# A change to a kernel

A Trainium2 kernel in raw Bass. Each change is traced through the code before it is run; then its result is given, and at the end why.

## The inputs

From the reference program:

~~~python
kernel_name = 'mk_perceiver_d2_seqx_r8_8bb12e'
~~~

The reference program's inputs, by name, type and shape:

~~~text
x: float32 [2, 128, 256]
ctx_512: float32 [2, 2048, 64]
L0_xattn_Wq: float32 [256, 256]
L0_xattn_Wkv_expand: float32 [512, 64]
L0_xattn_Wout: float32 [256, 256]
L0_attn_W_qkvz: float32 [12288, 256]
L0_attn_W_ba: float32 [64, 256]
L0_attn_conv_w: float32 [8192, 4]
L0_attn_dt_bias: float32 [32]
L0_attn_A_log: float32 [32]
L0_attn_norm_w: float32 [128]
L0_attn_W_out: float32 [256, 4096]
L0_ffn_w1: float32 [1024, 256]
L0_ffn_w2: float32 [256, 1024]
L1_xattn_Wq: float32 [2048, 256]
L1_xattn_w_kc_q: float32 [16, 128, 192]
L1_xattn_w_kc_kv: float32 [16, 128, 64]
L1_xattn_W_qr: float32 [16, 192, 64]
L1_xattn_W_kr: float32 [16, 64, 64]
L1_xattn_Wo: float32 [256, 2048]
L1_attn_W_kv_down: float32 [256, 64]
L1_attn_W_k_nope: float32 [64, 512]
L1_attn_W_k_rope: float32 [64, 256]
L1_attn_W_v: float32 [64, 512]
L1_attn_W_q_down: float32 [256, 192]
L1_attn_W_q_nope: float32 [192, 2048]
L1_attn_W_q_rope: float32 [192, 1024]
L1_attn_W_o: float32 [2048, 256]
L1_ffn_Wg: float32 [8, 256]
L1_ffn_W1: float32 [896, 256]
L1_ffn_W2: float32 [256, 896]
L1_ffn_W3: float32 [896, 256]
L1_ffn_A1: float32 [8, 32, 256]
L1_ffn_B1: float32 [8, 896, 32]
L1_ffn_A2: float32 [8, 32, 896]
L1_ffn_B2: float32 [8, 256, 32]
L1_ffn_A3: float32 [8, 32, 256]
L1_ffn_B3: float32 [8, 896, 32]
~~~

## The kernel

This version passes the check below. Parts that the changes do not touch are left out, as marked.

~~~python
from contextlib import ExitStack
import concourse.bass as bass
from concourse import mybir
F32 = mybir.dt.float32
BF16 = mybir.dt.bfloat16
U32 = mybir.dt.uint32
ALU = mybir.AluOpType
ACT = mybir.ActivationFunctionType
AX = mybir.AxisListType.X
P = 128
B = 2
D = 256
DC = D // P
TOK = B * P
CTX = 2048
LAT = 64
# ... lines 17 to 25 left out
X_H, X_K, X_CQ, X_R = 16, 128, 192, 64
XQ = X_CQ // 2
KT = CTX // P
# ... lines 29 to 47 left out
        self.eng, self.sem, self.n, self.at, self.per = eng, sem, 0, None, 0
# ... lines 49 to 52 left out
    def enter(self, i, first, per):
        self.at, self.per, self.start = i, per, self.n
        self.n -= first * per
        self.shift = first * per
    def leave(self, turns):
        used = self.n + self.shift - self.start
        assert used == self.per, used
        self.n, self.at = self.start + self.per * turns, None
def build(nc, a, upto=6):
    ctx = ExitStack()
    def sem(name):
        return ctx.enter_context(nc.semaphore(name))
    def sb(name, shape, dt=F32):
        return ctx.enter_context(nc.sbuf_tensor(name, shape, dt))
    with ctx:
        bk = [ctx.enter_context(nc.psum_tensor(f"bank{i}", [P, 512], F32))[:] for i in range(4)]
        scores = ctx.enter_context(nc.psum_tensor("scores", [P, 4, 512], F32))
        bk += [scores[:, i, :] for i in range(4)]
        X = sb("X", [P, B, D])
        cst = sb("cst", [P, C_ALL])
        xn = sb("xn", [P, B, D])
        xnT = sb("xnT", [P, DC, TOK])
# ... lines 75 to 80 left out
        ident = cst[:, C_ID:C_ID + P]
        env = dict(locals())
# ... lines 83 to 107 left out
            nc.gpsimd.tensor_tensor(rstd[:], veps[:], mhalf[:, 0:B], ALU.pow).then_inc(s["ln_rstd"], 1)
# ... lines 109 to 118 left out
        env.update(ln_vector=ln_vector, ln_gpsimd=ln_gpsimd, ln_tensor=ln_tensor, ln_scalar=ln_scalar, turned=turned)
        kept, bc = ctx.enter_context(ExitStack()), ctx.enter_context(ExitStack())
        def sb_kept(name, shape, dt=F32):
            return kept.enter_context(nc.sbuf_tensor(name, shape, dt))
        def sb_bc(name, shape, dt=F32):
            return bc.enter_context(nc.sbuf_tensor(name, shape, dt))
        env["w_d"] = early_d(a, sb_kept, sb_bc, sem, nc, env["pool_link"])
# ... lines 126 to 140 left out
            def _(sp):
                sp.dma_start(X[:], a["x"].rearrange("b t d -> t b d")).then_inc(s["x_in"], 16)
                sp.dma_start(cst[:, 0:C_LV], a["cst"][:, 0:C_LV]).then_inc(s["cst_in"], 16)
                sp.wait_ge(s["x_in"], 16)
                sp.wait_ge(s["cst_in"], 16)
            @block.vector
            def _(dve):
                dve.memset(ones[:], 1.0)
                dve.memset(mhalf[:], -0.5)
# ... lines 150 to 161 left out
                    def _(dve):
                        for used in env["used"]:
                            dve.sem_clear(used)
        with nc.Block() as block:
            @block.sync
            def _(sp):
                sp.dma_start(a["out"].rearrange("b t d -> t b d"), X[:]).then_inc(s["out_done"], 16)
                sp.wait_ge(s["out_done"], 16)
def stage_a(nc, a, env, own):
    X, xnT, bk, ident, cst, s = (env[k] for k in ("X", "xnT", "bk", "ident", "cst", "s"))
    link = env["dve_link"]
    def sb(name, shape, dt=F32):
        return own.enter_context(nc.sbuf_tensor("a_" + name, shape, dt))
    def sem(name):
        env["used"].append(own.enter_context(nc.semaphore("a_" + name)))
        return env["used"][-1]
# ... lines 178 to 180 left out
    wkv = sb("wkv", [LAT, 2 * D])
    wo = sb("wo", [P, DC, D])
# ... lines 183 to 187 left out
    S = sb("S", [P, B, 4, 4, P])
    nmax = sb("nmax", [P, B, 4, 4])
    sums = sb("sums", [P, B, 4, 4])
    rec = sb("rec", [P, B, 4, 4])
    PT = sb("PT", [P, B, 4, 4, P])
# ... lines 193 to 195 left out
    sc_mm, sc_masked, nmax_done, exp_done, tr_mm, tr_cp = (sem(n) for n in "sc_mm sc_masked nmax_done exp_done tr_mm tr_cp".split())
    rec_done, pv_mm, o_cp, ot_mm, ot_cp, y_mm = (sem(n) for n in "rec_done pv_mm o_cp ot_mm ot_cp y_mm".split())
    with nc.Block() as block:
        @block.sync
        def _(sp):
            for t, d in ((ctxT, "a_ctxT"), (wq, "a_wq"), (wkv, "a_wkv"), (wo, "a_wo")):
                sp.dma_start(t[:], a[d]).then_inc(loads, 16)
            env["prefetch"](sp, "a")
        @block.gpsimd
        def _(pool):
            pool.memset(wq_pad[:], 0.0).then_inc(padded, 1)
            pool.memset(wk_pad[:], 0.0).then_inc(padded, 1)
            env["ln_gpsimd"](0)
            pool.wait_ge(padded, 2)
            pool.wait_ge(loads, 64)
            pool.tensor_copy(wk_pad[:, :, 0:A_HD], wkv[:, 0:D].rearrange("p (h e) -> p h e", h=A_H)).then_inc(padded, 1)
            for c in range(DC):
                pool.tensor_copy(wq_pad[:, c, :, 0:A_HD],
                                 wq[:, c, :].rearrange("p (h e) -> p h e", h=A_H)).then_inc(padded, 1)
# ... lines 215 to 317 left out
        wo=[sb(f"b_wo{x}", [P, RATIO, D]) for x in range(2)], wba=sb("b_wba", [P, DC, 2 * G_V]),
        dtb=sb("b_dtb", [P, G_V]), alog=sb("b_alog", [P, G_V]), normw=sb("b_normw", [P, 1]),
        w_in=sem("b_w_in"), small_in=sem("b_small_in"), slab_in=[sem(f"b_slab_in{x}") for x in range(2)],
# ... lines 321 to 332 left out
def stage_b(nc, a, env, own):
    X, xnT, bk, ident, cst, s, mhalf, ones = (env[k] for k in ("X", "xnT", "bk", "ident", "cst", "s", "mhalf", "ones"))
    vlink, plink, alink = env["dve_link"], env["pool_link"], env["act_link"]
# ... lines 336 to 340 left out
    def sb(name, shape, dt=F32):
        return own.enter_context(nc.sbuf_tensor("b_" + name, shape, dt))
    def two(name, shape):
        return [sb(f"{name}{x}", shape) for x in range(2)]
    def sem(name):
        env["used"].append(own.enter_context(nc.semaphore("b_" + name)))
        return env["used"][-1]
    w = env["w_b"]
    slab, wz, wo, wba, dtb, alog, normw = w["slab"], w["wz"], w["wo"], w["wba"], w["dtb"], w["alog"], w["normw"]
    w_in, small_in, slab_in, wz_in, wo_in = w["w_in"], w["small_in"], w["slab_in"], w["wz_in"], w["wo_in"]
# ... lines 351 to 364 left out
    r2, vi = sb("r2", [P, 2, B]), sb("vi", [P, 2, B])
    rqs, rq2 = sb("rqs", [P, 2, B]), sb("rq2", [P, 2, B])
    nb = sb("nb", [P, 2, B, RATIO])
    so, hv, hr, hsc = two("so", [P, 4]), two("hv", [P, 4]), two("hr", [P, 4]), two("hsc", [P, 4])
# ... lines 369 to 388 left out
    with nc.Block() as block:
# ... lines 390 to 437 left out
            def body(i, more):
                if more:
                    for x in range(2):
                        pool.wait_ge(y_mm, 12 * i + 2 * LAST - 1 + x)
                        pool.tensor_tensor(T[x][:], I4[:], I4[:], ALU.mult).then_inc(t_reset, 1)
                    norm(i + 1)
                else:
                    env["w_d"]["rotate_latents"]()
                for x in range(2):
                    pool.wait_ge(h_var, 2 * i + x + 1)
                    pool.tensor_tensor(hr[x][:], hv[x][:], mhalf[:, 0:4], ALU.pow).then_inc(h_pow, 1)
# ... lines 449 to 466 left out
            def project(i, x, chunks=range(4)):
                if 0 in chunks:
                    pe.wait_ge(slab_in[x], 16 * i + 16)
                    if x or not isinstance(i, int) or i > 0:
                        pe.wait_ge(pads_cp, 2 * i + x)
                for ch in chunks:
                    for c in range(DC):
                        last = pe.matmul(PJ[ch // 2][:, ch % 2 * TOK:(ch % 2 + 1) * TOK],
                                         slab[x][:, (c * 4 + ch) * P:(c * 4 + ch + 1) * P], xnT[:, c, :],
                                         start=(c == 0), stop=(c == DC - 1))
                if 3 in chunks:
                    last.then_inc(proj_mm, 1)
# ... lines 479 to 738 left out
        def _(dve):
# ... lines 740 to 795 left out
            def keys(i):
# ... lines 797 to 828 left out
            def body(i, more):
# ... lines 830 to 884 left out
def stage_c(nc, a, env, own):
    X, bk, cst, s, xn, mhalf, ones = (env[k] for k in ("X", "bk", "cst", "s", "xn", "mhalf", "ones"))
    link, alink, plink = env["dve_link"], env["act_link"], env["pool_link"]
    FC = C_IN // P
    def sb(name, shape, dt=F32):
        return own.enter_context(nc.sbuf_tensor("c_" + name, shape, dt))
    def sem(name):
        env["used"].append(own.enter_context(nc.semaphore("c_" + name)))
        return env["used"][-1]
    w, w_in = env["w_c"]["w"], env["w_c"]["w_in"]
# ... lines 895 to 903 left out
    xq_done, tr_mm, tr_cp, h_mm, h_done, f_done, y_mm, idb = (sem(n) for n in "xq_done tr_mm tr_cp h_mm h_done f_done y_mm idb".split())
    TOT = [bk[1][:, 0:1], bk[7][:, 0:1]]
    with nc.Block() as block:
        @block.gpsimd
        def _(pool):
            env["ln_gpsimd"](2)
            pool.wait_ge(ss_done, 1)
            pool.tensor_tensor(rn[:, 0, :], ssg[:, 0, :], mhalf[:, 0:B], ALU.pow).then_inc(rn_done, 1)
            for b in range(B):
                pool.wait_ge(ss_done, b + 2)
                pool.tensor_tensor(rn[:, 1, b:b + 1], ssg[:, 1, b:b + 1], mhalf[:, 0:1], ALU.pow).then_inc(rn_done, 1)
        @block.scalar
        def _(act):
# ... lines 917 to 936 left out
        def _(pe):
# ... lines 938 to 956 left out
            for n in range(2):
# ... lines 958 to 961 left out
                last.then_inc(tr_mm, 1)
# ... lines 963 to 968 left out
            last.then_inc(y_mm, 1)
        @block.vector
        def _(dve):
            dve.tensor_copy(identb[:], cst[:, C_ID:C_ID + P]).then_inc(idb, 1)
            env["ln_vector"](2)
            def quantise(k, src, n, first, end, turn):
# ... lines 975 to 977 left out
                dve.wait_ge(rn_done, turn)
                for b in range(first, end):
                    link(dve.tensor_scalar(xs[:, b, 0:n], src[:, b, :], rn[:, k, b:b + 1], float(n) ** 0.5, ALU.mult, ALU.mult))
                link(dve.tensor_reduce(am[:, k, bs], xs[:, bs, 0:n], AX, ALU.max, apply_absolute_value=True))
                link(dve.tensor_scalar(am[:, k, bs], am[:, k, bs], 1e-5, None, ALU.max))
                link(dve.reciprocal(sc[:, k, bs], am[:, k, bs]))
                link(dve.tensor_scalar(sc[:, k, bs], sc[:, k, bs], 127.0, None, ALU.mult))
                for b in range(first, end):
                    link(dve.tensor_scalar(xr[:, b, 0:n], xs[:, b, 0:n], sc[:, k, b:b + 1], ROUND, ALU.mult, ALU.add))
                    link(dve.tensor_scalar(xr[:, b, 0:n], xr[:, b, 0:n], -ROUND, 127.0, ALU.add, ALU.min))
                    dve.tensor_scalar(xq[:, b, 0:n], xr[:, b, 0:n], -128.0, None, ALU.max).then_inc(xq_done, 1)
            def product_scale(k):
                dve.tensor_scalar(f[:, k, :], am[:, k, :], wmean[:, k:k + 1], 1.0 / 127.0, ALU.mult, ALU.mult).then_inc(f_done, 1)
            def quantise_weights(k):
                dve.wait_ge(tot_mm, k + 1)
                link(dve.tensor_scalar(wmean[:, k:k + 1], TOT[k], 1.0 / (C_IN * D), 1e-5, ALU.mult, ALU.max))
                link(dve.reciprocal(wscale[:, k:k + 1], wmean[:, k:k + 1]))
                link(dve.tensor_scalar(wr[k][:], w[k][:], wscale[:, k:k + 1], ROUND, ALU.mult, ALU.add))
                link(dve.tensor_scalar(wr[k][:], wr[k][:], -ROUND, 1.0, ALU.add, ALU.min))
                dve.tensor_scalar(wq[k][:], wr[k][:], -1.0, None, ALU.max).then_inc(wq_done, 1)
            quantise_weights(0)
            quantise(0, xn, D, 0, B, 1)
            product_scale(0)
            quantise_weights(1)
            for b in range(B):
                quantise(1, H, C_IN, b, b + 1, b + 2)
            product_scale(1)
            dve.wait_ge(f_done, 2)
            dve.wait_ge(y_mm, 1)
            for b in range(B):
# ... lines 1008 to 1358 stand in the diff
        wkvd=sb("e_wkvd", [P, DC, LAT]), wqd=sb("e_wqd", [P, DC, E_QR]),
        wkn=sb("e_wkn", [LAT, E_KV * E_NOPE]), wv=sb("e_wv", [LAT, E_KV * E_V]),
        wkr=sb("e_wkr", [LAT, E_KV, 2, 2, E_ROPE]),
        wqn=sb("e_wqn", [QH, 2, E_H * E_NOPE]),
        wqr=sb("e_wqr", [QH, 2, 2, E_H, E_ROPE]),
        wo=sb("e_wo", [P, E_H, D]), w_in=sem("e_w_in"), loads=5 + 2 * 3 + 2 * 3 + 1)
    def load(sp):
        for t, d in ((w["wkvd"], "e_wkvd"), (w["wqd"], "e_wqd"), (w["wkn"], "e_wkn"), (w["wv"], "e_wv"), (w["wqn"], "e_wqn")):
            sp.dma_start(t[:], a[d]).then_inc(w["w_in"], 16)
        kr = a["e_wkr"].rearrange("l (n e) -> l n e", n=E_KV)
        for twice in range(2):
            sp.dma_start(w["wkr"][:, :, 0, twice, :], kr).then_inc(w["w_in"], 16)
            for half in range(2):
                sp.dma_start(w["wkr"][:, :, 1, twice, half * RH:(half + 1) * RH], kr[:, :, (1 - half) * RH:(2 - half) * RH]).then_inc(w["w_in"], 16)
        for c in range(2):
            qr = a["e_wqr"][:, c, :].rearrange("p (h e) -> p h e", h=E_H)
            sp.dma_start(w["wqr"][:, c, 0], qr).then_inc(w["w_in"], 16)
            for half in range(2):
                sp.dma_start(w["wqr"][:, c, 1, :, half * RH:(half + 1) * RH], qr[:, :, (1 - half) * RH:(2 - half) * RH]).then_inc(w["w_in"], 16)
        sp.dma_start(w["wo"][:], a["e_wo"]).then_inc(w["w_in"], 16)
    w["load"] = load
    return w
def stage_e(nc, a, env, own):
    X, xnT, bk, ident, cst, s = (env[k] for k in ("X", "xnT", "bk", "ident", "cst", "s"))
    link = env["dve_link"]
    QH, RH = E_QR // 2, E_ROPE // 2
    NP = E_REP // 2
    def sb(name, shape, dt=F32):
        return own.enter_context(nc.sbuf_tensor("e_" + name, shape, dt))
    def two(name, shape):
        return [sb(f"{name}{x}", shape) for x in range(2)]
    def sem(name):
        env["used"].append(own.enter_context(nc.semaphore("e_" + name)))
        return env["used"][-1]
    w = env["w_e"]
    wkvd, wqd, wkn, wv, wkr, wqn, wqr, wo, w_in = w["wkvd"], w["wqd"], w["wkn"], w["wv"], w["wkr"], w["wqn"], w["wqr"], w["wo"], w["w_in"]
# ... lines 1395 to 1399 left out
    r1, r2 = sb("r1", [P, TOK]), sb("r2", [P, TOK])
    S, PT, oT = (two(n, [P, E_REP, P]) for n in ("S", "PT", "oT"))
    nmax, sums, rec = (two(n, [P, E_REP]) for n in ("nmax", "sums", "rec"))
    (kz, c_mm, c_cp, v_mm, v_cp, kn_mm, kr_mm, qn_mm, qr_mm, kn_cp, kr_cp, qn_cp, qr_cp, sc_mm, masked, nmax_done, exp_done,
     rec_done, norm_done, tr_mm, tr_cp, pv_mm, pv_cp, y_mm, x_acc) = (sem(n) for n in (
# ... lines 1405 to 1407 left out
    scale = (E_NOPE + E_ROPE) ** -0.5
    with nc.Block() as block:
        @block.sync
        def _(sp):
            env["prefetch"](sp, "e")
        @block.gpsimd
        def _(pool):
            env["ln_gpsimd"](4)
            for x in range(2):
                for hh in range(2):
                    pool.memset(krT[hh][x][:], 0.0).then_inc(kz, 1)
        @block.tensor
        def _(pe):
# ... lines 1421 to 1433 left out
            def project(n):
# ... lines 1435 to 1463 left out
            for n in range(E_KV):
# ... lines 1465 to 1470 left out
                for b in range(B):
                    if n:
                        pe.wait_ge(pv_cp, B * (n - 1) + b + 1)
                    tok = slice(b * P, (b + 1) * P)
# ... lines 1475 to 1498 left out
        def _(act):
# ... lines 1500 to 1516 left out
            for n in range(E_KV):
                for b in range(B):
                    act.wait_ge(nmax_done, B * n + b + 1)
                    for j in range(E_REP):
                        last = act.activation(S[b][:, j, :], S[b][:, j, :], ACT.Exp, bias=nmax[b][:, j:j + 1],
                                              accum_out=sums[b][:, j:j + 1])
# ... lines 1523 to 1531 left out
        def _(dve):
# ... lines 1533 to 1596 left out
def stage_f(nc, a, env, own):
    X, xnT, bk, ident, cst, s = (env[k] for k in ("X", "xnT", "bk", "ident", "cst", "s"))
    link = env["dve_link"]
# ... lines 1600 to 1602 left out
    def sb(name, shape, dt=F32):
        return own.enter_context(nc.sbuf_tensor("f_" + name, shape, dt))
    def sem(name):
        env["used"].append(own.enter_context(nc.semaphore("f_" + name)))
        return env["used"][-1]
    w = env["w_f"]
    wg, w1, w3, a1, a3, b1, b3, w2, a2, b2, w_in = w["wg"], w["w1"], w["w3"], w["a1"], w["a3"], w["b1"], w["b3"], w["w2"], w["a2"], w["b2"], w["w_in"]
    nm, sums, rs = sb("nm", [P, B]), sb("sums", [P, B]), sb("rs", [P, B])
# ... lines 1611 to 1621 left out
     rw_done, rw_mm, rw_cp, x2_done, x2s_done, a2_mm, a2_done, ams_done, y_mm) = (sem(n) for n in (
         "lg_mm nm_done ex_done mk_done mt_mm mt_cp a_mm am_done base_mm base_cp x1_mm x3_mm h1_done h3_done g_done gated "
         "rw_done rw_mm rw_cp x2_done x2s_done a2_mm a2_done ams_done y_mm").split())
# ... lines 1625 to 1629 left out
        def _(pool):
            env["ln_gpsimd"](5)
# ... lines 1632 to 1784 left out
    for half in range(2):
# ... lines 1786 to 1859 left out
~~~

## The check

Each version is built for the chip and then run in the instruction-level simulator with its race detector on. The run must end, and the outputs must be finite and agree with the reference within bounds. A version can fail by a data race, a semaphore race, a deadlock, NaN or inf, wrong values, a read of memory that it has not written, or a refusal by the build. The simulator fills memory that was never written with NaN and refuses most reads of bytes that still belong to an earlier tile. The race detector takes semaphore waits and drains, with what follows from them, as order. Queue order serves between TensorE's matmuls and transposes, except in the row-tile case below; on another engine it does not order a compute instruction's write after an earlier compute instruction's read, whatever the distance. It also counts as data races, when nothing orders them, two engines on one PSUM bank and 32-partition quadrant, reads included; two matmuls from different row tiles of one tiling mode into one bank and quadrant; and two Pool instructions in which different Q7 cores both read or both write the same 16 partitions, the cores being counted from each operand's start partition. A wait on an engine's compute instruction covers its earlier compute instructions. Most reads of SBUF or PSUM bytes last written under another tensor's name are refused, padding included.

## Change 1, to the kernel above

~~~diff
--- before.py
+++ after.py
@@ -1008,351 +1008,351 @@
                 link(dve.scalar_tensor_tensor(X[:, b, :], bk[6][:, b * D:(b + 1) * D], f[:, 1, b:b + 1], X[:, b, :], ALU.mult, ALU.add))
 def early_d(a, sb, sb_bc, sem, nc, link):
     w = dict(
-        KV=sb("d_KV", [P, KT, B, 2, LAT]), w128=[sb(f"d_w128{x}", [P, DC * X_K + X_CQ]) for x in range(2)],
-        w64=[sb(f"d_w64{x}", [X_R, X_CQ + LAT]) for x in range(2)], raw=sb_bc("d_raw", [P, KT, B, LAT]),
+        KV=sb("d_KV", [P, KT, B, LAT + 1]), w128=[sb(f"d_w128{x}", [P, DC * X_K + X_CQ]) for x in range(4)],
+        w64=[sb(f"d_w64{x}", [X_R, X_CQ + LAT]) for x in range(4)], raw=sb_bc("d_raw", [P, KT, B, LAT]),
         swapped=sb_bc("d_swapped", [P, KT, B, LAT]), rope=sb_bc("d_rope", [P, 2, KT, LAT]),
-        raw_in=sem("d_raw_in"), rope_in=sem("d_rope_in"), kv_done=sem("d_kv_done"), w_in=[sem(f"d_w_in{x}") for x in range(2)])
+        raw_in=sem("d_raw_in"), rope_in=sem("d_rope_in"), kv_one=sem("d_kv_one"), kv_done=sem("d_kv_done"),
+        w_in=[sem(f"d_w_in{x}") for x in range(4)])
     def load(sp):
         sp.dma_start(w["raw"][:], a["d_ctx"]).then_inc(w["raw_in"], 16)
         sp.dma_start(w["rope"][:], a["rope"]).then_inc(w["rope_in"], 16)
-        for x in range(2):
+        for x in range(4):
             sp.dma_start(w["w128"][x][:], a["d_w128"][x]).then_inc(w["w_in"][x], 16)
             sp.dma_start(w["w64"][x][:], a["d_w64"][x]).then_inc(w["w_in"][x], 16)
     def rotate_latents():
         HL = LAT // 2
         cos, sin = (w["rope"][:, k].unsqueeze(2).to_broadcast([P, KT, B, LAT]) for k in range(2))
+        nc.gpsimd.memset(w["KV"][:, :, :, LAT:LAT + 1], 1.0).then_inc(w["kv_one"], 1)
         nc.gpsimd.wait_ge(w["raw_in"], 16)
         nc.gpsimd.wait_ge(w["rope_in"], 16)
         nc.gpsimd.tensor_tensor(w["swapped"][:, :, :, 0:HL], w["raw"][:, :, :, HL:LAT], sin[:, :, :, 0:HL], ALU.mult)
         link(nc.gpsimd.tensor_tensor(w["swapped"][:, :, :, HL:LAT], w["raw"][:, :, :, 0:HL], sin[:, :, :, HL:LAT], ALU.mult))
         link(nc.gpsimd.tensor_tensor(w["raw"][:], w["raw"][:], cos, ALU.mult))
-        twice = [w[name][:].rearrange("p t b d -> p (t b) d").unsqueeze(2).to_broadcast([P, KT * B, 2, LAT]) for name in ("raw", "swapped")]
-        nc.gpsimd.tensor_tensor(w["KV"][:].rearrange("p t b h d -> p (t b) h d"), *twice, ALU.add).then_inc(w["kv_done"], 1)
+        nc.gpsimd.wait_ge(w["kv_one"], 1)
+        nc.gpsimd.tensor_tensor(w["KV"][:, :, :, 0:LAT], w["raw"][:], w["swapped"][:], ALU.add).then_inc(w["kv_done"], 1)
     w.update(load=load, rotate_latents=rotate_latents)
     return w
 def stage_d(nc, a, env, own):
     X, xnT, bk, ident, cst, s, scores = (env[k] for k in ("X", "xnT", "bk", "ident", "cst", "s", "scores"))
-    link, alink = env["dve_link"], env["act_link"]
-    HP = X_H // 2
-    KG = KT // 4
+    link = env["dve_link"]
+    G = X_H // 2
+    STEPS = G * B * 4
+    AHEAD = 10
+    ROWS = LAT + 1
     def sb(name, shape, dt=F32):
         return own.enter_context(nc.sbuf_tensor("d_" + name, shape, dt))
-    def two(name, shape, dt=F32):
-        return [sb(f"{name}{x}", shape, dt) for x in range(2)]
+    def several(name, n, shape):
+        return [sb(f"{name}{x}", shape) for x in range(n)]
     def sem(name):
         env["used"].append(own.enter_context(nc.semaphore("d_" + name)))
         return env["used"][-1]
     KV, w128, w64, w_in = env["w_d"]["KV"], env["w_d"]["w128"], env["w_d"]["w64"], env["w_d"]["w_in"]
-    KHM = two("KHM", [P, CTX], BF16)
-    KLH = two("KLH", [P, CTX], BF16)
-    kh, km, kr = two("kh", [P, 512], BF16), two("km", [P, 512], BF16), two("kr", [P, 512])
-    qh, wc = sb("qh", [P, TOK]), sb("wc", [XQ, 2, P])
-    r1, r2, qr = sb("r1", [XQ, 2, TOK]), sb("r2", [XQ, 2, TOK]), sb("qr", [XQ, 2, TOK])
-    QHH, QMM, QHL = two("QHH", [P, TOK], BF16), two("QMM", [P, TOK], BF16), two("QHL", [P, TOK], BF16)
-    qres = sb("qres", [P, TOK])
-    Pr = two("Pr", [P, CTX])
-    Pt = [sb(f"Pt{g}", [P, 4, P]) for g in range(KG)]
-    nm2, negm, sums, rc = sb("nm2", [P, B, 2]), sb("negm", [P, B]), sb("sums", [P, B]), sb("rc", [P, B])
+    KM = sb("KM", [P, CTX])
+    KA = several("KA", B, [ROWS, CTX])
+    QA, QM = several("QA", 3, [ROWS, B, TOK]), several("QM", 3, [P, TOK])
+    qh, wc = several("qh", 2, [P, TOK]), several("wc", 2, [XQ, 2, LAT])
+    r1, r2, qr = (several(n, 2, [XQ, 2, TOK]) for n in ("r1", "r2", "qr"))
+    PT = several("PT", 2, [P, 4, TOK])
+    nm, negm = sb("nm", [P, 2, B, 2, 4]), sb("negm", [P, 2, B * 2])
+    rec = sb("rec", [P, B, 2])
     ctxc = sb("ctxc", [P, B, X_H * LAT])
     wkv, wo = sb("wkv", [X_K, X_H, LAT]), sb("wo", [P, X_H, D])
-    ccT, wlo = two("ccT", [P, TOK]), sb("wlo", [P, HP, D])
-    tail_in = sem("tail_in")
-    (kvt_mm, kh_done, kr_done, k_high, km_done, k_done, qh_done, f1_mm, f1_cp, f2_mm, rope_done, f3_mm, q_done, sc_mm, max_done, exp_done, rc_done, tr_mm,
-     tr_act, tr_dve, pv_mm, ev_done) = (sem(n) for n in (
-         "kvt_mm kh_done kr_done k_high km_done k_done qh_done f1_mm f1_cp f2_mm rope_done f3_mm q_done sc_mm max_done exp_done rc_done tr_mm "
-         "tr_act tr_dve pv_mm ev_done").split())
-    KB = [bk[0], bk[1], bk[2]]
-    TP, CT, FB = [bk[0], bk[1]], bk[2], bk[3]
-    def pairs(eng, body):
-        body(0, True, False)
-        with eng.Fori(1, HP - 1) as p:
-            body(p, False, False)
-        body(HP - 1, False, True)
+    ccT, wlo = sb("ccT", [P, G, TOK]), sb("wlo", [P, G, D])
+    (tail_in, ka_in, ones_set, kt_mm, kt_cp, f1_mm, f1_cp, f2_mm, rope_mul, rope_done, f3_mm, q_done, mx_mm, mx_done,
+     negm_done, row_mm, row_cp, st_mm, exp_done, pv_mm, rec_done, ev_done, w_mm, w_cp, ct_mm, ct_cp, y_mm) = (sem(n) for n in (
+         "tail_in ka_in ones_set kt_mm kt_cp f1_mm f1_cp f2_mm rope_mul rope_done f3_mm q_done mx_mm mx_done "
+         "negm_done row_mm row_cp st_mm exp_done pv_mm rec_done ev_done w_mm w_cp ct_mm ct_cp y_mm").split())
+    MX, PV, FB = [bk[0], bk[1]], bk[2], bk[3]
+    KB = [bk[4], bk[5], bk[6], bk[0]]
+    ST = [scores[:, 0:2, :].rearrange("p g k -> p (g k)"), scores[:, 2:4, :].rearrange("p g k -> p (g k)")]
+    Y = [bk[4], bk[5]]
+    def front_bank(h):
+        return PV if h in (1, 3) else FB
+    def front_at(n):
+        g, k = n // 8 + 2, n % 8
+        return (2 * g + k // 3, k % 3) if g < G and k < 6 else None
+    def fold_at(n):
+        return {47 + k: k for k in range(7)}.get(n, 7 if n == 55 else None)
+    def turn_at(n):
+        return n - 56 if 56 <= n < 63 else None
     with nc.Block() as block:
         @block.sync
         def _(sp):
+            sp.wait_ge(kt_cp, 4)
+            for b in range(B):
+                sp.dma_start(KA[b][0:LAT, :], KM[b * LAT:(b + 1) * LAT, :]).then_inc(ka_in, 16)
+            def next_weights(h):
+                sp.wait_ge(f2_mm, h - 3)
+                sp.dma_start(w128[h % 4][:], a["d_w128"][h]).then_inc(w_in[h % 4], 16)
+                sp.dma_start(w64[h % 4][:], a["d_w64"][h]).then_inc(w_in[h % 4], 16)
+            for h in range(4, 8):
+                next_weights(h)
             sp.dma_start(wo[:], a["d_wo"]).then_inc(tail_in, 16)
             sp.dma_start(wkv[:], a["d_wkv"]).then_inc(tail_in, 16)
             env["prefetch"](sp, "d")
-            with sp.Fori(0, HP - 1) as p:
-                for x in range(2):
-                    sp.wait_ge(f2_mm, 2 * p + x + 1)
-                    sp.dma_start(w128[x][:], a["d_w128"][bass.ds(2 * p + 2 + x, 1)].rearrange("h p n -> (h p) n")).then_inc(w_in[x], 16)
-                    sp.dma_start(w64[x][:], a["d_w64"][bass.ds(2 * p + 2 + x, 1)].rearrange("h p n -> (h p) n")).then_inc(w_in[x], 16)
+            for h in range(8, X_H):
+                next_weights(h)
         @block.gpsimd
         def _(pool):
+            for b in range(B):
+                pool.memset(KA[b][LAT:ROWS, :], 1.0).then_inc(ones_set, 1)
             env["ln_gpsimd"](3)
+            for h in range(X_H):
+                x = h % 2
+                pool.wait_ge(rope_mul, h + 1)
+                if h >= 2:
+                    pool.wait_ge(f3_mm, h - 1)
+                pool.tensor_tensor(qr[x][:], r1[x][:], r2[x][:], ALU.add).then_inc(rope_done, 1)
         @block.tensor
         def _(pe):
-            def turn_keys(k):
-                if k >= 3:
-                    pe.wait_ge(kr_done, k - 2)
-                    pe.wait_ge(kh_done, k - 2)
+            pe.wait_ge(env["w_d"]["kv_done"], 1)
+            for k in range(4):
                 for j in range(4):
-                    last = pe.transpose(KB[k % 3][:, j * P:(j + 1) * P],
-                                        KV[:, 4 * (k % 4) + j, k // 4].rearrange("p h d -> p (h d)"), ident)
-                last.then_inc(kvt_mm, 1)
-            pe.wait_ge(env["w_d"]["kv_done"], 1)
-            for k in range(3):
-                turn_keys(k)
+                    last = pe.transpose(KB[k][:, j * P:(j + 1) * P], KV[:, 4 * k + j, :, 0:LAT], ident)
+                last.then_inc(kt_mm, 1)
             env["ln_tensor"](3)
             pe.wait_ge(s["ln_xT"], env["turned"](3))
-            def front1(p, x):
-                h = 2 * p + x
-                pe.wait_ge(w_in[x], 32 * p + 32)
-                pe.wait_ge(q_done, h)
+            def front1(h):
+                x, bank = h % 4, front_bank(h)
+                pe.wait_ge(w_in[x], 32 * (h // 4) + 32)
+                if h >= 4:
+                    pe.wait_ge(q_done, h)
+                elif h >= 2:
+                    pe.wait_ge(q_done, h - 1)
                 for c in range(DC):
-                    pe.matmul(FB[:, 0:TOK], w128[x][:, c * X_K:(c + 1) * X_K], xnT[:, c, :], start=(c == 0), stop=(c == DC - 1))
+                    pe.matmul(bank[:, 0:TOK], w128[x][:, c * X_K:(c + 1) * X_K], xnT[:, c, :], start=(c == 0), stop=(c == DC - 1))
                 for half in range(2):
-                    last = pe.matmul(FB[0:XQ, TOK + half * P:TOK + (half + 1) * P].rearrange("p (b d) -> p b d", b=B),
-                                     w64[x][:, half * XQ:(half + 1) * XQ],
-                                     w64[x][:, X_CQ:].unsqueeze(1).to_broadcast([X_R, B, LAT]), start=True, stop=True)
+                    last = pe.matmul(bank[0:XQ, TOK + half * LAT:TOK + (half + 1) * LAT], w64[x][:, half * XQ:(half + 1) * XQ],
+                                     w64[x][:, X_CQ:], start=True, stop=True)
                 last.then_inc(f1_mm, 1)
-            def front2(p, x):
-                pe.wait_ge(f1_cp, 2 * p + x + 1)
+            def front2(h):
+                x, bank = h % 4, front_bank(h)
+                pe.wait_ge(f1_cp, h + 1)
                 for half in range(2):
-                    last = pe.matmul(FB[0:XQ, half * TOK:(half + 1) * TOK], w128[x][:, DC * X_K + half * XQ:DC * X_K + (half + 1) * XQ],
-                                     qh[:], start=True, stop=True)
+                    last = pe.matmul(bank[0:XQ, half * TOK:(half + 1) * TOK], w128[x][:, DC * X_K + half * XQ:DC * X_K + (half + 1) * XQ],
+                                     qh[h % 2][:], start=True, stop=True)
                 last.then_inc(f2_mm, 1)
-            def front3(p, x):
-                pe.wait_ge(rope_done, 2 * p + x + 1)
+            def front3(h):
+                x, bank = h % 2, front_bank(h)
+                pe.wait_ge(rope_done, h + 1)
                 for half in range(2):
-                    last = pe.matmul(FB[:, 0:TOK], wc[:, half, :], qr[:, half, :], start=(half == 0), stop=(half == 1))
+                    pe.matmul(bank[0:LAT, 0:TOK], wc[x][:, half, :], qr[x][:, half, :], start=(half == 0), stop=(half == 1))
+                for half in range(2):
+                    last = pe.matmul(bank[LAT:P, 0:P], wc[x][:, half, :], qr[x][:, half, P:TOK], start=(half == 0), stop=(half == 1))
                 last.then_inc(f3_mm, 1)
-            def turn(m, b, g):
-                if g >= 2:
-                    pe.wait_ge(tr_act, 2 * m + g - 1)
-                elif not (isinstance(m, int) and m == 0):
-                    pe.wait_ge(tr_dve, 2 * m + g - 1)
+            def front(h, part):
+                (front1, front2, front3)[part](h)
+            def maxima(m):
+                g, hh, c = m // 8, m % 8 // 4, m % 4
+                keys, q = slice(c * 512, (c + 1) * 512), slice(hh * P, (hh + 1) * P)
+                pe.wait_ge(q_done, 2 * g + hh + 1)
+                if m:
+                    pe.wait_ge(mx_done, 2 * m - 1)
+                pe.matmul(MX[0], QA[g % 3][0:LAT, 0, q], KM[0:LAT, keys], start=True, stop=True).then_inc(mx_mm, 1)
+                if m:
+                    pe.wait_ge(mx_done, 2 * m)
+                pe.matmul(MX[1], QM[g % 3][LAT:P, q], KM[LAT:P, keys], start=True, stop=True).then_inc(mx_mm, 1)
+            def rows(g):
+                pe.wait_ge(negm_done, g + 1)
+                pe.wait_ge(q_done, min(2 * g + 4, X_H))
+                if g == G - 1:
+                    pe.wait_ge(w_cp, 7)
+                for k in range(2 * B):
+                    last = pe.matmul(FB[LAT:ROWS, k * P:(k + 1) * P], negm[:, g % 2, k:k + 1], ident, start=True, stop=True)
+                last.then_inc(row_mm, 1)
+            def score(n):
+                g, b, t = n // 8, n // 4 % 2, n % 4
+                if n == 0:
+                    pe.wait_ge(ka_in, 16 * B)
+                    pe.wait_ge(ones_set, B)
+                if n % 8 == 0:
+                    pe.wait_ge(row_cp, g + 1)
+                if n >= 2:
+                    pe.wait_ge(exp_done, n - 1)
                 for j in range(4):
-                    at = (4 * g + j) * P
-                    last = pe.transpose(TP[g % 2][:, j * P:(j + 1) * P], Pr[b][:, at:at + P], ident)
-                last.then_inc(tr_mm, 1)
-            def weigh(m, b):
-                pe.wait_ge(ev_done, m)
-                for g in range(KG):
-                    pe.wait_ge(tr_act if g < 2 else tr_dve, 2 * m + g % 2 + 1)
-                    for j in range(4):
-                        t = 4 * g + j
-                        last = pe.matmul(CT[:, 0:LAT], Pt[g][:, j, :], KV[:, t, b, 0, :], start=(t == 0), stop=(t == KT - 1))
-                last.then_inc(pv_mm, 1)
-            front1(0, 0)
-            turn_keys(3)
-            front2(0, 0)
-            turn_keys(4)
-            front3(0, 0)
-            turn_keys(5)
-            def body(p, first, last_pair):
-                for x in range(2):
-                    for b in range(B):
-                        n = 4 * p + 2 * x + b
-                        nxt = (p, 1) if x == 0 else (p + 1, 0)
-                        more = not (last_pair and x == 1)
-                        pe.wait_ge(q_done, 2 * p + x + 1)
-                        pe.wait_ge(exp_done, n)
-                        before = not (first and x == 0 and b == 0)
-                        if first and x == 0 and b == 1:
-                            pe.wait_ge(kr_done, 2 * KG)
-                        if before:
-                            turn(n - 1, 1 - b, 0)
-                            turn(n - 1, 1 - b, 1)
-                        if first and x == 0:
-                            pe.wait_ge(k_done, KG * (b + 1))
-                        tok = slice(b * P, (b + 1) * P)
-                        for g in range(KG):
-                            keys = slice(g * 512, (g + 1) * 512)
-                            pe.matmul(scores[:, g, :], QHH[x][:, tok], KHM[b][:, keys], start=True, stop=False)
-                            pe.matmul(scores[:, g, :], QMM[x][:, tok], KHM[b][:, keys], start=False, stop=False)
-                            pe.matmul(scores[:, g, :], QHL[x][:, tok], KLH[b][:, keys], start=False, stop=True).then_inc(sc_mm, 1)
-                        if first and x == 0 and b == 0:
-                            turn_keys(6)
-                            turn_keys(7)
-                        if before:
-                            turn(n - 1, 1 - b, 2)
-                            turn(n - 1, 1 - b, 3)
-                        if more and b == 0:
-                            front1(*nxt)
-                        if more and b == 1:
-                            front3(*nxt)
-                        if before:
-                            weigh(n - 1, 1 - b)
-                        if more and b == 0:
-                            front2(*nxt)
-            pairs(pe, body)
-            pe.wait_ge(exp_done, 4 * HP)
-            for g in range(KG):
-                turn(4 * HP - 1, 1, g)
-            weigh(4 * HP - 1, 1)
+                    key = (4 * t + j) * P
+                    last = pe.matmul(ST[n % 2][:, j * TOK:(j + 1) * TOK], KA[b][:, key:key + P], QA[g % 3][:, b, :], start=True, stop=True)
+                last.then_inc(st_mm, 1)
+            def weigh(n):
+                g, b, t = n // 8, n // 4 % 2, n % 4
+                pe.wait_ge(exp_done, n + 1)
+                if t == 0 and n:
+                    pe.wait_ge(ev_done, n // 4)
+                for j in range(4):
+                    for hh in range(2):
+                        last = pe.matmul(PV[:, hh * ROWS:(hh + 1) * ROWS], PT[n % 2][:, j, hh * P:(hh + 1) * P], KV[:, 4 * t + j, b, :],
+                                         start=(t + j + hh == 0), stop=(t == 3 and j == 3), skip_group_check=True)
+                if t == 3:
+                    last.then_inc(pv_mm, 1)
+            def fold(k):
+                if k == 0:
+                    pe.wait_ge(tail_in, 32)
+                    pe.wait_ge(row_cp, G - 1)
+                elif k == 7:
+                    pe.wait_ge(row_cp, G)
+                else:
+                    pe.wait_ge(w_cp, k)
+                for hh in range(2):
+                    last = pe.matmul(FB[hh * LAT:(hh + 1) * LAT, 0:D], wkv[:, 2 * k + hh, :], wo[:, 2 * k + hh, :], start=True, stop=True)
+                last.then_inc(w_mm, 1)
+            def turn(k):
+                pe.wait_ge(ev_done, 2 * k + 2)
+                if k:
+                    pe.wait_ge(ct_cp, k)
+                else:
+                    pe.wait_ge(w_cp, G)
+                for b in range(B):
+                    last = pe.transpose(FB[:, b * P:(b + 1) * P], ctxc[:, b, k * P:(k + 1) * P], ident)
+                last.then_inc(ct_mm, 1)
+            def project(k):
+                for b in range(B):
+                    last = pe.matmul(Y[b][:, 0:D], ccT[:, k, b * P:(b + 1) * P], wlo[:, k, :], start=(k == 0), stop=(k == G - 1))
+                if k == G - 1:
+                    last.then_inc(y_mm, 1)
+            pe.wait_ge(kt_cp, 4)
+            front1(0)
+            front1(1)
+            front2(0)
+            front2(1)
+            front3(0)
+            maxima(0)
+            front3(1)
+            front1(2)
+            maxima(1)
+            front1(3)
+            front2(2)
+            maxima(2)
+            front2(3)
+            maxima(3)
+            front3(2)
+            maxima(4)
+            front3(3)
+            for m in range(5, 8):
+                maxima(m)
+            maxima(8)
+            rows(0)
+            maxima(9)
+            score(0)
+            for n in range(STEPS):
+                if n + AHEAD < 8 * G:
+                    maxima(n + AHEAD)
+                if front_at(n):
+                    front(*front_at(n))
+                if fold_at(n) is not None:
+                    fold(fold_at(n))
+                if n % 8 == 6 and n // 8 + 1 < G:
+                    rows(n // 8 + 1)
+                if turn_at(n) is not None:
+                    turn(turn_at(n))
+                if n + 1 < STEPS:
+                    score(n + 1)
+                weigh(n)
+            pe.wait_ge(ct_cp, G - 1)
+            for k in range(4):
+                project(k)
+            turn(G - 1)
+            for k in range(4, G - 1):
+                project(k)
+            pe.wait_ge(ct_cp, G)
+            project(G - 1)
         @block.scalar
         def _(act):
-            def split_keys(k):
-                b, keys, bank = k // 4, slice(k % 4 * 512, (k % 4 + 1) * 512), KB[k % 3]
-                act.wait_ge(kvt_mm, k + 1)
-                if k >= 2:
-                    act.wait_ge(kr_done, k - 1)
-                act.copy(kh[k % 2][:], bank).then_inc(kh_done, 1)
-                act.wait_ge(kh_done, k + 1)
-                act.copy(KHM[b][0:LAT, keys], kh[k % 2][0:LAT, :])
-                act.copy(KLH[b][LAT:P, keys], kh[k % 2][LAT:P, :]).then_inc(k_high, 1)
-            split_keys(0)
-            split_keys(1)
-            split_keys(2)
             env["ln_scalar"](3)
-            def front1(p, x):
-                act.wait_ge(f1_mm, 2 * p + x + 1)
-                act.copy(qh[:], FB[:, 0:TOK])
-                act.copy(wc[:].rearrange("p f d -> p (f d)"), FB[0:XQ, TOK:2 * TOK]).then_inc(f1_cp, 1)
-            def front3(p, x):
-                act.wait_ge(f3_mm, 2 * p + x + 1)
-                act.copy(QHL[x][0:LAT, :], FB[0:LAT, 0:TOK])
-                act.copy(QHH[x][:], FB[:, 0:TOK]).then_inc(qh_done, 1)
-            def keep(m, h, b):
-                act.wait_ge(rc_done, m + 1)
-                act.wait_ge(pv_mm, m + 1)
-                at = slice(h * LAT, (h + 1) * LAT) if isinstance(h, int) else bass.ds(h * LAT, LAT)
-                act.activation(ctxc[:, b, at], CT[:, 0:LAT], ACT.Copy, scale=rc[:, b:b + 1]).then_inc(ev_done, 1)
-            def turn(m):
-                for g in range(2):
-                    act.wait_ge(tr_mm, 4 * m + g + 1)
-                    act.copy(Pt[g][:].rearrange("p j q -> p (j q)"), TP[g]).then_inc(tr_act, 1)
-            front1(0, 0)
-            split_keys(3)
-            front3(0, 0)
-            split_keys(4)
-            split_keys(5)
-            def body(p, first, last_pair):
-                for x in range(2):
-                    for b in range(B):
-                        n = 4 * p + 2 * x + b
-                        nxt = (p, 1) if x == 0 else (p + 1, 0)
-                        more = not (last_pair and x == 1)
-                        if not (first and x == 0 and b == 0):
-                            turn(n - 1)
-                        if first and x == 0 and b == 0:
-                            split_keys(6)
-                            split_keys(7)
-                        if more:
-                            (front1 if b == 0 else front3)(*nxt)
-                        act.wait_ge(max_done, n + 1)
-                        act.activation(Pr[b][:], scores[:].rearrange("p g k -> p (g k)"), ACT.Exp, bias=negm[:, b:b + 1],
-                                       accum_out=sums[:, b:b + 1]).then_inc(exp_done, 1)
-                        if not (first and x == 0 and b == 0):
-                            keep(n - 1, 2 * p + x - (b == 0), 1 - b)
-            pairs(act, body)
-            turn(4 * HP - 1)
-            keep(4 * HP - 1, X_H - 1, 1)
+            def front1(h):
+                x, bank = h % 2, front_bank(h)
+                act.wait_ge(f1_mm, h + 1)
+                act.copy(qh[x][:], bank[:, 0:TOK])
+                act.copy(wc[x][:].rearrange("p f d -> p (f d)"), bank[0:XQ, TOK:TOK + 2 * LAT]).then_inc(f1_cp, 1)
+            def front3(h):
+                g, hh, bank = h // 2, h % 2, front_bank(h)
+                q = slice(hh * P, (hh + 1) * P)
+                act.wait_ge(f3_mm, h + 1)
+                act.copy(QA[g % 3][0:LAT, :, q], bank[0:LAT, 0:TOK].rearrange("p (b t) -> p b t", b=B))
+                act.copy(QM[g % 3][LAT:P, q], bank[LAT:P, 0:P]).then_inc(q_done, 1)
+            def rows(g):
+                act.wait_ge(row_mm, g + 1)
+                act.copy(QA[g % 3][LAT:ROWS, :, :].rearrange("p b t -> p (b t)"), FB[LAT:ROWS, :]).then_inc(row_cp, 1)
+            for h in range(2):
+                front1(h)
+            front3(0)
+            front3(1)
+            front1(2)
+            front1(3)
+            front3(2)
+            front3(3)
+            rows(0)
+            for n in range(STEPS):
+                act.wait_ge(st_mm, n + 1)
+                act.activation(PT[n % 2][:].rearrange("p j t -> p (j t)"), ST[n % 2], ACT.Exp).then_inc(exp_done, 1)
+                if front_at(n) and front_at(n)[1] != 1:
+                    h, part = front_at(n)
+                    (front1 if part == 0 else front3)(h)
+                k = fold_at(n)
+                if k is not None:
+                    act.wait_ge(w_mm, k + 1)
+                    act.copy(wlo[:, k, :], FB[:, 0:D]).then_inc(w_cp, 1)
+                if n % 8 == 6 and n // 8 + 1 < G:
+                    rows(n // 8 + 1)
         @block.vector
         def _(dve):
+            for k in range(4):
+                dve.wait_ge(kt_mm, k + 1)
+                dve.tensor_copy(KM[:, k * 512:(k + 1) * 512], KB[k]).then_inc(kt_cp, 1)
             env["ln_vector"](3)
-            def split_keys(k):
-                b, keys, kx = k // 4, slice(k % 4 * 512, (k % 4 + 1) * 512), k % 2
-                dve.wait_ge(kh_done, k + 1)
-                dve.tensor_tensor(kr[kx][:], KB[k % 3], kh[kx][:], ALU.subtract).then_inc(kr_done, 1)
-                dve.wait_ge(kr_done, k + 1)
-                dve.tensor_copy(KHM[b][LAT:P, keys], kr[kx][LAT:P, :])
-                dve.tensor_copy(km[kx][0:LAT, :], kr[kx][0:LAT, :]).then_inc(km_done, 1)
-                dve.wait_ge(km_done, k + 1)
-                dve.wait_ge(k_high, k + 1)
-                dve.tensor_tensor(KLH[b][0:LAT, keys], kr[kx][0:LAT, :], km[kx][0:LAT, :], ALU.subtract).then_inc(k_done, 1)
-            def split_queries(p, x):
-                dve.wait_ge(qh_done, 2 * p + x + 1)
-                link(dve.tensor_tensor(qres[:], FB[:, 0:TOK], QHH[x][:], ALU.subtract))
-                link(dve.tensor_copy(QMM[x][:], qres[:]))
-                dve.tensor_tensor(QHL[x][LAT:P, :], qres[LAT:P, :], QMM[x][LAT:P, :], ALU.subtract).then_inc(q_done, 1)
-            for k in range(4):
-                split_keys(k)
-            def rotate(p, x):
-                dve.wait_ge(f2_mm, 2 * p + x + 1)
-                q = FB[0:XQ].rearrange("p (f t) -> p f t", f=2)
+            def rotate(h):
+                x, bank = h % 2, front_bank(h)
+                q = bank[0:XQ].rearrange("p (f t) -> p f t", f=2)
                 cq = cst[0:XQ, C_CQ:C_CQ + 2 * TOK].rearrange("p (f t) -> p f t", f=2)
                 sq = cst[0:XQ, C_SQ:C_SQ + 2 * TOK].rearrange("p (f t) -> p f t", f=2)
-                dve.tensor_tensor(r1[:], q, cq, ALU.mult)
+                dve.wait_ge(f2_mm, h + 1)
+                if h >= 2:
+                    dve.wait_ge(rope_done, h - 1)
+                dve.tensor_tensor(r1[x][:], q, cq, ALU.mult)
                 for half in range(2):
-                    last = dve.tensor_tensor(r2[:, half, :], q[:, 1 - half, :], sq[:, half, :], ALU.mult)
-                link(last)
-                dve.tensor_tensor(qr[:], r1[:], r2[:], ALU.add).then_inc(rope_done, 1)
-            def turn(m):
-                for g in range(2, KG):
-                    dve.wait_ge(tr_mm, 4 * m + g + 1)
-                    dve.tensor_copy(Pt[g][:].rearrange("p j q -> p (j q)"), TP[g % 2]).then_inc(tr_dve, 1)
-            rotate(0, 0)
-            split_keys(4)
-            split_queries(0, 0)
-            split_keys(5)
-            def body(p, first, last_pair):
-                for x in range(2):
-                    for b in range(B):
-                        n = 4 * p + 2 * x + b
-                        nxt = (p, 1) if x == 0 else (p + 1, 0)
-                        more = not (last_pair and x == 1)
-                        if b == 1 and more:
-                            rotate(*nxt)
-                        for k in range(2):
-                            dve.wait_ge(sc_mm, 4 * n + 2 * k + 2)
-                            last = dve.tensor_reduce(nm2[:, b, k:k + 1], scores[:, 2 * k:2 * k + 2, :].rearrange("p g k -> p (g k)"),
-                                                     AX, ALU.max, negate=True)
-                        link(last)
-                        dve.tensor_tensor(negm[:, b:b + 1], nm2[:, b, 0:1], nm2[:, b, 1:2], ALU.min).then_inc(max_done, 1)
-                        if not (first and x == 0 and b == 0):
-                            dve.wait_ge(exp_done, n)
-                            dve.reciprocal(rc[:, 1 - b:2 - b], sums[:, 1 - b:2 - b]).then_inc(rc_done, 1)
-                            turn(n - 1)
-                        if first and x == 0 and b == 0:
-                            split_keys(6)
-                            split_keys(7)
-                        if b == 1 and more:
-                            split_queries(*nxt)
-            body(0, True, False)
-            per = 10
-            with dve.Fori(1, HP - 1) as p:
-                link.enter(p, 1, per)
-                body(p, False, False)
-                link.leave(HP - 2)
-            body(HP - 1, False, True)
-            dve.wait_ge(exp_done, 4 * HP)
-            dve.reciprocal(rc[:, 1:2], sums[:, 1:2]).then_inc(rc_done, 1)
-            turn(4 * HP - 1)
-    ct_mm, ct_cp, w_mm, w_cp, y_mm = (sem(n) for n in "ct_mm ct_cp w_mm w_cp y_mm".split())
-    with nc.Block() as block:
-        @block.tensor
-        def _(pe):
-            pe.wait_ge(tail_in, 32)
-            for q in range(HP + 1):
-                if q < HP:
-                    if q >= 2:
-                        pe.wait_ge(ct_cp, q - 1)
-                    for b in range(B):
-                        last = pe.transpose(bk[q % 2][:, b * P:(b + 1) * P], ctxc[:, b, q * P:(q + 1) * P], ident)
-                    last.then_inc(ct_mm, 1)
-                    if q >= 2:
-                        pe.wait_ge(w_cp, q - 1)
-                    for hh in range(2):
-                        last = pe.matmul(bk[2 + q % 2][hh * LAT:(hh + 1) * LAT, 0:D], wkv[:, 2 * q + hh, :], wo[:, 2 * q + hh, :],
-                                         start=True, stop=True)
-                    last.then_inc(w_mm, 1)
-                if q >= 1:
-                    k = q - 1
-                    pe.wait_ge(ct_cp, k + 1)
-                    pe.wait_ge(w_cp, k + 1)
-                    for b in range(B):
-                        last = pe.matmul(bk[4 + b][:, 0:D], ccT[k % 2][:, b * P:(b + 1) * P], wlo[:, k, :],
-                                         start=(k == 0), stop=(k == HP - 1))
-                    last.then_inc(y_mm, 1)
-        @block.scalar
-        def _(act):
-            for k in range(HP):
-                act.wait_ge(w_mm, k + 1)
-                act.copy(wlo[:, k, :], bk[2 + k % 2][:, 0:D]).then_inc(w_cp, 1)
-        @block.vector
-        def _(dve):
-            for k in range(HP):
+                    last = dve.tensor_tensor(r2[x][:, half, :], q[:, 1 - half, :], sq[:, half, :], ALU.mult)
+                last.then_inc(rope_mul, 1)
+            def maxima(m):
+                g, hh, c = m // 8, m % 8 // 4, m % 4
+                for b in range(B):
+                    dve.wait_ge(mx_mm, 2 * m + b + 1)
+                    dve.tensor_reduce(nm[:, g % 2, b, hh, c:c + 1], MX[b], AX, ALU.max, negate=True).then_inc(mx_done, 1)
+                if m % 8 == 7:
+                    dve.wait_ge(mx_done, 2 * m + 2)
+                    dve.tensor_reduce(negm[:, g % 2, :], nm[:, g % 2].rearrange("p b h c -> p (b h) c"), AX, ALU.min).then_inc(negm_done, 1)
+            def evacuate(q):
+                g, b = q // 2, q % 2
+                pv = PV[:, 0:2 * ROWS].rearrange("p (h e) -> p h e", h=2)
+                dve.wait_ge(pv_mm, q + 1)
+                dve.reciprocal(rec[:, b, :], pv[:, :, LAT]).then_inc(rec_done, 1)
+                dve.wait_ge(rec_done, q + 1)
+                dve.tensor_tensor(ctxc[:, b, g * P:(g + 1) * P].rearrange("p (h e) -> p h e", h=2), pv[:, :, 0:LAT],
+                                  rec[:, b, :].unsqueeze(2).to_broadcast([P, 2, LAT]), ALU.mult).then_inc(ev_done, 1)
+            def turn(k):
                 dve.wait_ge(ct_mm, k + 1)
-                if k >= 2:
-                    dve.wait_ge(y_mm, k - 1)
-                dve.tensor_copy(ccT[k % 2][:], bk[k % 2][:, 0:TOK]).then_inc(ct_cp, 1)
-            dve.wait_ge(y_mm, HP)
-            for b in range(B):
-                link(dve.tensor_tensor(X[:, b, :], X[:, b, :], bk[4 + b][:, 0:D], ALU.add))
+                dve.tensor_copy(ccT[:, k, :], FB[:, 0:TOK]).then_inc(ct_cp, 1)
+            rotate(0)
+            rotate(1)
+            maxima(0)
+            maxima(1)
+            rotate(2)
+            maxima(2)
+            rotate(3)
+            for m in range(3, AHEAD):
+                maxima(m)
+            for n in range(STEPS):
+                if n and n % 4 == 0:
+                    evacuate(n // 4 - 1)
+                if n + AHEAD < 8 * G:
+                    maxima(n + AHEAD)
+                if front_at(n) and front_at(n)[1] == 1:
+                    rotate(front_at(n)[0])
+                if turn_at(n) is not None:
+                    turn(turn_at(n))
+            evacuate(2 * G - 1)
+            turn(G - 1)
+            dve.wait_ge(y_mm, 1)
+            for b in range(B):
+                link(dve.tensor_tensor(X[:, b, :], X[:, b, :], Y[b][:, 0:D], ALU.add))
 def early_e(a, sb, sem):
     QH, RH = E_QR // 2, E_ROPE // 2
     w = dict(
~~~

### Trace

1. Hunks in the diff's order.
 - `early_d`: `KV` becomes `[P, KT, B, 65]` with a ones column. `w128`, `w64` and `w_in` go from two to four, and `kv_one` is new.
 - `stage_d` buffers: bf16 key and query splits go. `KM`, `KA`, `QA`, `QM`, `PT`, `nm`, `negm`, `rec` and a full `ccT` come. There are 27 semaphores.
 - Banks: `MX`=bk0,1; `PV`=bk2; `FB`=bk3; `ST`=bk4-5 and bk6-7; `KB`=bk4,5,6,0; `Y`=bk4,5.
 - SP: `KM` to `KA` copies and static weight loads. Pool: ones rows and the rope sum.
 - PE, ACT and DVE: 64 unrolled steps. The tail block is folded in.

2. Space. Kept part: `KV` 16384 to 8320 bytes, `w128` +3584, `w64` +2048, net -2432. Stage part: the large old tiles total about 100352 bytes, the new ones 102400. The sum falls slightly. The semaphore tuple has 14+13=27 targets and the string has the same 27 names.

3. `KV` producers. Pool sets column 64 with `kv_one`, waits on it, then adds raw and swapped into columns 0:64 with `kv_done`. Both halves of `swapped` are covered, since the linked second half also covers the earlier one. The two `link` calls remain two, so loop counts hold. PE waits `kv_done` 1, which covers the memset.

4. Key turn. `KV[:, 4 * k + j, :, 0:LAT]` is `[128, 2, 64]` with stride 65, giving partition b*64+d. Would the builder take a three-dimensional transpose input? It is 128 elements per partition, and later dims are element steps, as the Trainium skill's SBUF page describes operands. No printed line shows a rank check, so this stays a small risk. Banks 4,5,6,0 are read by DVE under `kt_mm`, and PE waits `kt_cp` 4 before reusing them. The lines of `ln_tensor` are left out.

5. `KA`: SP waits `kt_cp` 4 and copies `KM` rows b*64.. into rows 0:64. Pool writes row 64, a legal start. `score(0)` waits `ka_in` 32 and `ones_set` 2. All 65 rows exist.

6. Weights. Head 4 uses slot 0 and waits `w_in[0]` 64. SP loads it after `f2_mm` 1, so head 0's front1 and front2 have both read. Head 15 waits 32*3+32=128, the fourth load. Only one load of a slot is outstanding at a wait. SP meets `f2_mm` 1..4 early, so `tail_in` is not starved.

7. Prologue. PE: front1(0), front1(1), front2(0), front2(1), front3(0), maxima(0), front3(1), front1(2), ... ACT: front1(0,1), front3(0,1), front1(2,3), front3(2,3), rows(0). DVE: rotate(0,1), maxima(0,1), rotate(2), maxima(2), rotate(3).
 - front1(2) needs `q_done` 1 and front1(3) needs 2: ACT's front3(0) and front3(1) give them.
 - maxima(2) needs `mx_done` 3 and 4, from DVE maxima(1), before rotate(2); front2(2) is already issued on PE.
 - maxima(4) needs `mx_done` 7, after rotate(3), whose front2(3) precedes it.
 No cycle.

8. Rope. DVE writes `r1[x]`, `r2[x]`. For h>=2 it waits `rope_done` h-1, Pool's read of h-2. Pool waits `rope_mul` h+1 and `f3_mm` h-1 before rewriting `qr[x]`. ACT rewrites `qh`, `wc` after `f1_mm` h+1, which lies behind front3(h-2) on PE. front3(h) waits `rope_done`, so DVE has finished reading the bank. All orders are semaphore orders.

9. Maxima. `MX[0]` comes only from rows 0:64, `MX[1]` only from rows 64:128. Could two row tiles meet in one bank? No, the banks differ. bk0 rewrite for m waits `mx_done` 2m-1, bk1 waits 2m; DVE's numbers for m-1 are exactly those. `QM` rows 0:64 are never read. `nm[g % 2]` is rewritten after `mx_mm` of maxima(8g), issued at step 8g-10. rows(g-2) at 8g-18 had waited `negm_done` g-1, so the old reduce is done. rows(g-2) also completed reading `negm` by then.

10. Bias row. `rows(g)` puts four `[1,128]` products at partition 64, k=b*2+hh. ACT copies them as (b t) with t=hh*128+token, which matches. The negated maxima take `ALU.min`, correct. `FB` free? rows(1) at n=6 waits `q_done` 6, heads 4 and 5, whose front3 ran at n=2 and n=5. Front1(6) at n=8 follows score(8), which waited `row_cp` 2.

11. `QA[g % 3]`: head 2g is written at step 8g-14 under `f3_mm`; the last score of group g-3 was issued at 8g-18. Closed. A key-tile score takes K=65, N=256; two outputs fit a 2 KiB bank.

12. `ST` and `PT`. score(n) waits `exp_done` n-1, the read by exp(n-2). exp(n) overwrites `PT[n % 2]` after `st_mm` n+1; score(n) is queued behind weigh(n-2), and a wait covers earlier instructions. Closed for n=2, 30, 63.

13. `PV`. Only t+j+hh==0 has start. By the Trainium skill's PSUM page that clears the bits of the whole bank on these quadrants, so the hh=1 columns are overwritten first and then added to. Does the early front in bk2 collide? rows(0) waits `q_done` 4 first. weigh(4) waits `ev_done` 1; DVE's evacuate(0) needs `pv_mm` 1 from weigh(3), already issued. `rec[:, b]` at q rewrites what q-2 read: `pv_mm` q+1 lies behind weigh(4q), which waited `ev_done` q. Column 64 holds the sums.

14. Folds. fold(0) at n=47 waits `row_cp` 7, from rows(6) at 46. fold(k) waits `w_cp` k, supplied by ACT at step 46+k, whose exp needs score(46+k), issued at 45+k. rows(7) at 54 waits `w_cp` 7, fold(7) at 55 waits `row_cp` 8, turn(0) at 56 waits `w_cp` 8. `FB` passes hand to hand.

15. Turns. turn(6) at 62 needs `ev_done` 14; DVE does evacuate(13) at 56 after weigh(55). turn(7) needs 16 from evacuate(15) after the loop, and PE finishes weigh(63) before that wait. DVE's turn(6) at 62 follows evacuate(14), needing weigh(59). No loop.

16. `Y` overlays bk4,5; exp(62) was waited through weigh(62). `wlo` is complete under `w_cp` 8 and `ccT` under `ct_cp` 7, then 8. Rows hh*64+e agree between `ctxc` and `wlo`. The X update waits `y_mm` 1.

17. DVE reads one PSUM tensor per instruction. Pool touches SBUF only. ACT's Exp has no bias argument; the default zero is the builder's affair and unseen.

18. This trace found no printed line that leaves an access unordered or unwritten. The riskiest access is `QA` row 64 through the shared `FB`, closed by the `q_done`, `w_cp` and `row_cp` waits. The residual risk is a builder refusal of the transpose operand. The forecast is a pass.

Verdict before the run: it passes the check (chance of passing: 77 in 100).

### Result

The version was refused by the build.

~~~text
AssertionError: matmul: the stationary operand (lhsT) lowers to [[2080, 128], [65, 2], [1, 64]], which must be a [K, M] pattern with exactly one free dimension (got 3 dims including the partition dim); slice or rearrange lhsT so its free dims merge (the compiler back end: "RHS AP can only have one free dimension")
  line 1856, in kernel: build(nc, a, UPTO)
  line 159, in build: st(nc, a, env, own)
  line 1106, in stage_d: @block.tensor
  line 1111, in _: last = pe.transpose(KB[k][:, j * P:(j + 1) * P], KV[:, 4 * k + j, :, 0:LAT], ident)
~~~

## Trying a fix

Step 4 named this risk. The message's stationary operand `[[2080, 128], [65, 2], [1, 64]]` is its `KV[:, 4 * k + j, :, 0:LAT]`: the ones column makes the batch step 65, so two runs of 64 cannot merge. One transpose per batch supplies one free dimension. Separately, Pool's unwaited partition-64 memsets need `ones_set` before later full-height writes.

~~~diff
--- before.py
+++ after.py
@@ -1097,4 +1097,5 @@
             for b in range(B):
                 pool.memset(KA[b][LAT:ROWS, :], 1.0).then_inc(ones_set, 1)
+            pool.wait_ge(ones_set, B)
             env["ln_gpsimd"](3)
             for h in range(X_H):
@@ -1109,5 +1110,6 @@
             for k in range(4):
                 for j in range(4):
-                    last = pe.transpose(KB[k][:, j * P:(j + 1) * P], KV[:, 4 * k + j, :, 0:LAT], ident)
+                    for b in range(B):
+                        last = pe.transpose(KB[k][b * LAT:(b + 1) * LAT, j * P:(j + 1) * P], KV[:, 4 * k + j, b, 0:LAT], ident)
                 last.then_inc(kt_mm, 1)
             env["ln_tensor"](3)
~~~

Each transpose now has 64 stationary columns with step 1 and lands at partition 0 or 64, so `KM` keeps its rows. `kt_mm` still counts once per bank. The added Pool wait orders core 0's memsets on partition 64 before core 4's writes there in `qr`, a hazard the refusal may have hidden. No space or count changes. What remains is that the build never reached the rest of the stage, including `skip_group_check` and the default Exp bias. A pass is the likelier outcome. Chance of passing: 70 in 100.

The patched version was refused by the build.

~~~text
DOES NOT COMPILE: (Matmult: I-3176)Source Kernel "kernel:"File "kernel.py",line 1113 [INTERNAL_ERROR] [NCC_IBIR151] PSUM partition on transpose matrix multiplication outputs must be 0, got partition 64 instead!
[cut]
~~~

### A second try, on top of the first

The first refusal is gone, but the first patch fell short: its split brought in a refusal of its own. Line 1113 is the new `pe.transpose`, and the message wants PSUM partition 0 for a transpose output where it got 64. With `b` = 1 the output rows are `b * LAT:(b + 1) * LAT`, so 64 to 127. The separate single-run operands are still needed, because `KV` has a batch step of 65. They must also land at `b * LAT`, since `KM`, the copies to `KA` and the `maxima` operands rest on those rows. A plain matmul with `ident` moving gives the same product, `lhsT.T @ ident`. The stage already uses that form in `rows`, which writes partition 64, and `fold` writes rows 64 to 127 with plain matmuls. Every other printed `pe.transpose` in `stage_d` starts at partition 0. The message is cut after its stack lines.

~~~diff
--- before.py
+++ after.py
@@ -1111,5 +1111,5 @@
                 for j in range(4):
                     for b in range(B):
-                        last = pe.transpose(KB[k][b * LAT:(b + 1) * LAT, j * P:(j + 1) * P], KV[:, 4 * k + j, b, 0:LAT], ident)
+                        last = pe.matmul(KB[k][b * LAT:(b + 1) * LAT, j * P:(j + 1) * P], KV[:, 4 * k + j, b, 0:LAT], ident, start=True, stop=True)
                 last.then_inc(kt_mm, 1)
             env["ln_tensor"](3)
~~~

A plain matmul may start its output at partition 64, as the printed `fold` does, and its 64 columns by 128 tokens fit the bank. Each product is complete with `start` and `stop`, so clearing bits again loses no data. `kt_mm` still rises once per bank. The values come through a matmul with ones and zeros, so they should stay within bounds. A later back-end refusal or a race in a left-out helper remains possible, but a pass is likelier. Chance of passing: 76 in 100.

The patched version passed the check.

The run confirms the one-run operands and plain matmuls; the patched version was not run on a chip. It cures the fault, giving up transposes for twice as many matmuls. The `ones_set` wait was not tested alone and is not proven needed: it adds Pool order and rests partly on left-out lines. The first try names `qr`, which has `XQ` = 96 partitions, but Pool's `ln_gpsimd` comes between the memsets and `qr`. Its printed line writes `rstd`, whose shape and surrounding waits are left out, so neither pair is shown to race.

## Why change 1 failed

The builder's message sets the rule: a stationary operand has one free dimension. The Trainium skill's TensorE page gives a transpose as `in.T @ identity`, so the data is that operand. Before the change each latent stood twice side by side, and `rearrange("p h d -> p (h d)")` gave one contiguous run. The second refusal adds a limit on where a transpose's output starts, to which the plain matmul is not subject.

On a chip. The build refuses this version, so no program exists and nothing reaches a chip.

The trace in hindsight. Step 4 reached the right line, wrote out "`[128, 2, 64]` with stride 65" and asked whether the builder would take it. It then closed with "No printed line shows a rank check, so this stays a small risk". The absence of a visible check was taken as permission. The SBUF page cited there concerns how later dims are addressed, which does not settle how many a stationary operand may have.

The printed code gave a contrast: the removed transpose flattened its operand, and every other stationary operand in the new block is a plain slice with one free dimension. That should have raised the risk well above small.

Step 18 named the refusal as residual and still forecast a pass. The space sums of step 2 and its 27 names recount correctly. The trace had no reason to meet the limit on a transpose's output partition, since its own output started at 0; the first try brought that in, although the patched version shows that a plain matmul may start there.

To carry over. When padding or an extra column is put inside a tensor that feeds a transpose or a matmul's stationary side, write out the operand's [step, count] list and check that the free dims merge into one. When such a transpose is split, check the start partition of each output too.
